# A change to a kernel

A Trainium2 kernel in Tile for eight cores. Each change is traced through the code before it is run; then its result is given, and at the end why.

## The inputs

From the reference program:

~~~python
kernel_name = 'mk_adaln_d1_jaxref_r8_09cd5b'
_drawn_inputs = setup_float32
def setup_float32(seed: int=0):
    np.random.seed(seed)
    _w = jnp.asarray
    def _L0_attn_setup():
        import jax, jax.numpy as jnp
        import numpy as np
        D = 128
        key = jax.random.key(0)
        ks = jax.random.split(key, 7)
        s = 1.0 / np.sqrt(D)
        return {'x': jax.random.normal(ks[0], (4, 256, D), dtype=jnp.float32), 'Wq': jax.random.uniform(ks[1], (D, D), jnp.float32, -s, s), 'bq': jax.random.uniform(ks[2], (D,), jnp.float32, -s, s), 'Wk': jax.random.uniform(ks[3], (D, D), jnp.float32, -s, s), 'bk': jax.random.uniform(ks[4], (D,), jnp.float32, -s, s), 'Wv': jax.random.uniform(ks[5], (D, D), jnp.float32, -s, s), 'bv': jax.random.uniform(ks[6], (D,), jnp.float32, -s, s)}
    _L0_attn_in = _L0_attn_setup()
    def _L0_ffn_setup():
        import jax, jax.numpy as jnp
        import numpy as np
        EMBED_DIM = 128
        HIDDEN_DIM = 512
        NUM_EXPERTS = 8
        TOP_K = 2
        key = jax.random.key(0)
        ks = jax.random.split(key, 4)
        std1 = float(np.sqrt(2.0 / EMBED_DIM))
        std2 = float(np.sqrt(2.0 / HIDDEN_DIM))
        x = jax.random.normal(ks[0], (1, 256, EMBED_DIM), dtype=jnp.float32)
        w_router = jax.random.normal(ks[1], (EMBED_DIM, NUM_EXPERTS), dtype=jnp.float32) * 0.02
        w1 = jax.random.normal(ks[2], (NUM_EXPERTS, EMBED_DIM, HIDDEN_DIM), dtype=jnp.float32) * std1
        b1 = jnp.zeros((NUM_EXPERTS, HIDDEN_DIM), dtype=jnp.float32)
        w2 = jax.random.normal(ks[3], (NUM_EXPERTS, HIDDEN_DIM, EMBED_DIM), dtype=jnp.float32) * std2
        b2 = jnp.zeros((NUM_EXPERTS, EMBED_DIM), dtype=jnp.float32)
        return {'x': x, 'w_router': w_router, 'w1': w1, 'b1': b1, 'w2': w2, 'b2': b2}
    _L0_ffn_in = _L0_ffn_setup()
    _L0_c = _w((lambda *s: np.random.randn(*s).astype(np.float32) * 0.05)(4, 128))
    _L0_wmod = _w((lambda *s: np.random.randn(*s).astype(np.float32) * 0.05)(128, 6 * 128) * 128 ** (-0.5))
    _d = {'L0_attn_x': _L0_attn_in['x'], 'L0_attn_Wq': _L0_attn_in['Wq'], 'L0_attn_bq': _L0_attn_in['bq'], 'L0_attn_Wk': _L0_attn_in['Wk'], 'L0_attn_bk': _L0_attn_in['bk'], 'L0_attn_Wv': _L0_attn_in['Wv'], 'L0_attn_bv': _L0_attn_in['bv'], 'L0_ffn_w_router': _L0_ffn_in['w_router'], 'L0_ffn_w1': _L0_ffn_in['w1'], 'L0_ffn_b1': _L0_ffn_in['b1'], 'L0_ffn_w2': _L0_ffn_in['w2'], 'L0_ffn_b2': _L0_ffn_in['b2'], 'L0_c': _L0_c, 'L0_wmod': _L0_wmod}
    _x0 = _d['L0_attn_x']
    _d['L0_attn_x'] = jax.random.normal(jax.random.fold_in(jax.random.key(0), 1), (4, 1024, 128), dtype=_x0.dtype)
    del _x0
    return _d
def setup_float32(seed=0):
    import zlib
    import numpy as np
    out = dict(_drawn_inputs(seed))
    spreads = {'L0_ffn_b1': (0.0, 0.8), 'L0_ffn_b2': (0.0, 0.8)}
    factors = {'L0_attn_bq': 3.924, 'L0_attn_bk': 8.0, 'L0_attn_bv': 3.66}
    for name, (base, spread) in spreads.items():
        noise = np.random.default_rng([zlib.crc32(name.encode()), seed]).standard_normal(out[name].shape)
        drawn = base * np.exp(spread * noise) if base else spread * noise
        out[name] = jnp.asarray(drawn.astype(out[name].dtype))
    for name, factor in factors.items():
        out[name] = (out[name] * factor).astype(out[name].dtype)
    return out
def setup_inputs():
    return {k: jnp.asarray(v).astype(jnp.bfloat16) for k, v in setup_float32(0).items()}
~~~

## The kernel

This version passes the check below.

~~~python
from contextlib import ExitStack
import concourse.bass as bass
from concourse import mybir
from concourse.libnrt import (
    PhysicalAddress,
    get_dma_mask_from_physical,
    logical_to_physical_core_id,
)
ACT = mybir.ActivationFunctionType
ALU = mybir.AluOpType
AX = mybir.AxisListType
BF16 = mybir.dt.bfloat16
F32 = mybir.dt.float32
U32 = mybir.dt.uint32
P = 128
D = 128
E = 8
H = 512
NC = 8
T = 4
ARMS = 256
PAIRS = ((0, 2), (2, 2))
Q = 64
A = 16
PIECES = 3
NT = 2 * T
NEAR = 4
def input_shard_spec():
    batch = ("core_a", "core_b")
    return {
        "L0_attn_x": (batch, None, None),
        "L0_c": (batch, None),
    }
def _send_plan(arm):
    rank = arm.logical % NC
    node = arm.node_id_4
    base = arm.logical - rank
    phys = [logical_to_physical_core_id(base + r, node, trn_type="TRN2") for r in range(NC)]
    masks = [get_dma_mask_from_physical(phys[r], phys[0]) for r in range(NC)]
    return rank, PhysicalAddress.from_phys(phys[0], node_id=node), masks
def kernel(tc, ins, outs):
    nc = tc.nc
    out = outs[0]
    x = ins["L0_attn_x"]
    ET = mybir.EngineType
    with ExitStack() as ctx:
        const = ctx.enter_context(tc.sbuf_pool(name="const", bufs=1))
        work = ctx.enter_context(tc.sbuf_pool(name="work", bufs=2))
        gpool = ctx.enter_context(tc.sbuf_pool(name="gpool", bufs=6))
        psT = ctx.enter_context(tc.psum_pool(name="psT", bufs=2))
        psM = ctx.enter_context(tc.psum_pool(name="psM", bufs=2))
        def big():
            return psS.tile([P, 1024], F32, name="big", tag="big")
        def stt(dtype=F32):
            return psT.tile([P, 512], dtype, name="stt", tag="stt")
        def mid(dtype=F32):
            return psM.tile([P, 512], dtype, name="mid", tag="mid")
        front = ExitStack()
        attn = ExitStack()
        ps1 = front.enter_context(tc.psum_pool(name="ps1", bufs=1))
        ps_t = [ps1.tile([P, 512], BF16, name=f"ps_t{g}", tag=f"t{g}") for g in range(3)]
        ps_x = mid()
        ps_g = ps1.tile([P, 512], F32, name="ps_g")
        whole = [const.tile([P, n, 2 * D], BF16, name=f"every{i}") for i, n in enumerate((NC, 4, 4))]
        for ev in whole:
            nc.vector.memset(ev[:].bitcast(U32), 0)
        every = [ev[:] for ev in whole]
        with tc.manual_schedule():
            junk = const.tile([P, 512], BF16, name="junk")
            nc.gpsimd.memset(junk[:], 0.5)
            ident = const.tile([P, P], BF16, name="ident")
            nc.gpsimd.memset(ident[:], 1.0)
            nc.gpsimd.affine_select(
                out=ident[:], in_=ident[:], compare_op=ALU.is_equal, fill=0.0, base=0,
                pattern=[[-1, P]], channel_multiplier=1,
            )
            epst = const.tile([P, 1], F32, name="epst")
            nc.gpsimd.memset(epst[:], 1e-5)
            one4 = const.tile([P, 4], F32, name="one4")
            nc.gpsimd.memset(one4[:, 0:4:2], 0.0)
            nc.gpsimd.memset(one4[:, 1:4:2], 1.0)
            unfold = const.tile([P, P], BF16, name="unfold")
            nc.gpsimd.tensor_copy(out=unfold[:], in_=ident[:])
            nc.gpsimd.memset(unfold[0:1, :], -1.0)
            nc.gpsimd.memset(unfold[:, 0:1], 0.0)
            ones0 = const.tile([P, P], BF16, name="ones0")
            nc.gpsimd.memset(ones0[:], 0.0)
            nc.gpsimd.memset(ones0[:, 0:1], 1.0)
            e0 = const.tile([1, P], BF16, name="e0")
            nc.gpsimd.memset(e0[:], 0.0)
            nc.gpsimd.memset(e0[:, 0:1], 1.0)
            xn = const.tile([P, NT, D], BF16, name="xn")
            nc.gpsimd.memset(xn[:, :, 0:1], 1.0)
            gqk = const.tile([P, D], BF16, name="gqk")
            nc.gpsimd.memset(gqk[:, 0:1], 0.0)
            eidx = const.tile([P, E], F32, name="eidx")
            nc.gpsimd.iota(eidx[:], pattern=[[1, E]], base=0, channel_multiplier=0,
                           allow_small_or_imprecise_dtypes=True)
            tmask = const.tile([P, T], F32, name="tmask")
            nc.gpsimd.memset(tmask[:], 1.0)
            for base, sign in ((0, 1), (E - 1, -1)):
                nc.gpsimd.affine_select(
                    out=tmask[:], in_=tmask[:], compare_op=ALU.is_ge, fill=0.0, base=base,
                    pattern=[[-E * sign, T]], channel_multiplier=sign,
                )
            mhalf = const.tile([P, 2], F32, name="mhalf")
            nc.gpsimd.memset(mhalf[:], -0.5)
            fix = const.tile([P, 2], F32, name="fix")
            nc.gpsimd.memset(fix[:, 0:1], 1.0)
            nc.gpsimd.memset(fix[:, 1:2], 0.0)
            nc.gpsimd.memset(fix[0:1, 0:1], 0.0)
            nc.gpsimd.memset(fix[0:1, 1:2], 1.0)
            vt = const.tile([P, NT, D + 1], BF16, name="vt")
            nc.gpsimd.memset(vt[:, :, D : D + 1], 1.0)
        cc = ctx.enter_context(
            tc.collective(replica_groups=[list(range(NC))], shared_outs=[ev[:] for ev in whole], sems=4)
        )
        recv = cc.sems
        with tc.manual_schedule():
            nc.scalar.preload_act_table_set("natural_log_exp_and_others")
            xs = const.tile([P, 2, T, D], BF16, name="xs")
            x_v = x.rearrange("b (h p j) d -> (b p) h j d", h=2, p=P, j=T)
            nc.sync.dma_start(out=xs[:, 0], in_=x_v[:, 0])
            nc.scalar.dma_start(out=xs[:, 1], in_=x_v[:, 1])
            ccol = const.tile([P, 1], BF16, name="ccol")
            nc.sync.dma_start(out=ccol[:], in_=ins["L0_c"].rearrange("b d -> d b"))
            wmod = const.tile([P, 6, D], BF16, name="wmod")
            nc.scalar.dma_start(out=wmod[:], in_=ins["L0_wmod"].rearrange("k (s d) -> k s d", s=6))
            wq = const.tile([P, D], BF16, name="wq")
            nc.sync.dma_start(out=wq[:], in_=ins["L0_attn_Wq"][:, :])
            wk = const.tile([P, D], BF16, name="wk")
            nc.scalar.dma_start(out=wk[:], in_=ins["L0_attn_Wk"][:, :])
            wv = const.tile([P, D], BF16, name="wv")
            nc.sync.dma_start(out=wv[:], in_=ins["L0_attn_Wv"][:, :])
            bq = const.tile([P, 1], BF16, name="bq")
            nc.sync.dma_start(out=bq[:], in_=ins["L0_attn_bq"].rearrange("(d o) -> d o", o=1))
            bv = const.tile([1, D], BF16, name="bv")
            nc.sync.dma_start(out=bv[:], in_=ins["L0_attn_bv"].rearrange("(o d) -> o d", o=1))
            half_pe = nc.tensor.partition_id() % 2
            w1 = const.tile([P, E, P, 4], BF16, name="w1")
            w2 = const.tile([P, E, 4, D], BF16, name="w2")
            wr = const.tile([P, E], BF16, name="wr")
            b1 = const.tile([P, E, 4], BF16, name="b1")
            b1r = const.tile([1, 2, H], BF16, name="b1r")
            for g in range(0, E, 2):
                nc.sync.dma_start(
                    out=w1[:, g : g + 2],
                    in_=ins["L0_ffn_w1"][g : g + 2].rearrange("e d (p c) -> d e p c", p=P),
                )
                nc.sync.dma_start(
                    out=w2[:, g : g + 2],
                    in_=ins["L0_ffn_w2"][g : g + 2].rearrange("e (p c) d -> p e c d", p=P),
                )
                if g == 0:
                    nc.sync.dma_start(out=b1r[:], in_=ins["L0_ffn_b1"].rearrange("(o e) h -> o e h", o=1)[:, 0:2])
                    nc.sync.dma_start(out=wr[:], in_=ins["L0_ffn_w_router"][:, :])
                    nc.sync.dma_start(out=b1[:], in_=ins["L0_ffn_b1"].rearrange("e (p c) -> p e c", p=P))
                    rank_sp = nc.sync.partition_id()
                    half = rank_sp % 2
                    xo = const.tile([P, T, D], BF16, name="xo")
                    x_own = x[:, bass.ds(half * (T * P), T * P), :]
                    nc.sync.dma_start(
                        out=xo[:, 0:2], in_=x_own.rearrange("b (p j) d -> (b p) j d", p=P)[:, 0:2]
                    )
                    for j in range(2):
                        for h in range(2):
                            nc.sync.dma_start(
                                out=xo[j * Q : (j + 1) * Q, 2 + h],
                                in_=x_own.rearrange("o (a h b j) d -> (o b) a h j d", a=A, b=4, h=2)[:, :, h, 2 + j],
                            )
            ce = const.tile([P, 1], F32, name="ce")
            nc.scalar.activation(out=ce[:], in_=ccol[:], func=ACT.Exp, scale=-1.0)
            xt = xs[:].rearrange("p h j d -> p (h j) d")
            st = const.tile([P, NT, 6], F32, name="st")
            mv1 = const.tile([P, NT, 2], F32, name="mv1")
            rstd = const.tile([P, NT], F32, name="rstd")
            lnv = const.tile([P, NT], F32, name="lnv")
            scol = const.tile([P, 1], BF16, name="scol")
            def bn(t):
                nc.vector.bn_stats(out=st[:, t], in_=xt[:, t])
            def aggr(t):
                nc.vector.bn_aggr(out=mv1[:, t], in_=st[:, t])
            def inv_std(g):
                s = slice(g * 4, g * 4 + 4)
                nc.scalar.activation(out=lnv[:, s], in_=mv1[:, s, 1], func=ACT.Ln, bias=epst[:])
                nc.scalar.activation(out=rstd[:, s], in_=lnv[:, s], func=ACT.Exp, scale=-0.5)
            nmr3 = const.tile([P, 1], F32, name="nmr3")
            def warm(k, n=512, dst=None):
                dst = ps_x if dst is None else dst
                for _ in range(k):
                    nc.tensor.matmul(dst[:, 0:n], lhsT=junk[:, 0:P], rhs=junk[:, 0:n], start=True, stop=True)
            warm(6)
            ps_w = mid()
            ps_v = stt()
            mqk = const.tile([P, D], BF16, name="mqk")
            uq = const.tile([P, 1], F32, name="uq")
            wvT = const.tile([P, D], BF16, name="wvT")
            ps_m = stt()
            bn(0)
            for t in range(1, 5):
                bn(t)
                aggr(t - 1)
            inv_std(0)
            nc.vector.tensor_scalar(out=ce[:], in0=ce[:], scalar1=1.0, scalar2=None, op0=ALU.add)
            bn(5)
            aggr(4)
            nc.vector.reciprocal(out=ce[:], in_=ce[:])
            bn(6)
            aggr(5)
            nc.vector.tensor_tensor(out=scol[:], in0=ccol[:], in1=ce[:], op=ALU.mult)
            bn(7)
            aggr(6)
            nc.vector.scalar_tensor_tensor(
                out=nmr3[:], in0=mv1[:, 3, 0:1], scalar=-1.0, in1=rstd[:, 3:4], op0=ALU.mult, op1=ALU.mult
            )
            aggr(7)
            nc.tensor.matmul(ps_w[:, 0:128], lhsT=wq[:], rhs=wk[:], start=True, stop=True)
            for i, s in enumerate((0, 1, 3, 4)):
                nc.tensor.matmul(ps_m[:, i : i + 1], lhsT=wmod[:, s], rhs=scol[:], start=True, stop=True)
            for i, s in enumerate((2, 5)):
                nc.tensor.matmul(ps_g[:, i * D : i * D + D], lhsT=scol[:].to_broadcast([P, P]), rhs=wmod[:, s],
                                 start=True, stop=True)
            nc.tensor.matmul(ps_v[:, 0:128], lhsT=wv[:], rhs=ident[:], start=True, stop=True)
            nc.scalar.copy(out=mqk[:], in_=ps_w[:, 0:128])
            inv_std(1)
            warm(1)
            nc.tensor.matmul(ps_w[:, 128:129], lhsT=wk[:], rhs=bq[:], start=True, stop=True)
            nc.scalar.copy(out=uq[:], in_=ps_w[:, 128:129])
            modc = const.tile([P, 4], F32, name="modc")
            gsg = const.tile([P, 2, D], F32, name="gsg")
            gab = const.tile([P, 2, D], F32, name="gab")
            gate = const.tile([P, 2, D], F32, name="gate")
            def gate_op(step, i=0):
                raw = ps_g[:, i * D : i * D + D]
                if step == 0:
                    nc.vector.tensor_scalar(
                        out=gsg[:, i], in0=raw, scalar1=0.0, scalar2=-0.5, op0=ALU.is_ge, op1=ALU.add
                    )
                elif step == 1:
                    nc.vector.scalar_tensor_tensor(
                        out=gab[:, i], in0=raw, scalar=4.0, in1=gsg[:, i], op0=ALU.mult, op1=ALU.mult
                    )
                else:
                    nc.vector.scalar_tensor_tensor(
                        out=gate[:, i], in0=gab[:, i], scalar=0.5, in1=gsg[:, i], op0=ALU.max, op1=ALU.mult
                    )
            uT = const.tile([P, NT, P], BF16, name="uT")
            groups = ((0, 4), (4, 2), (6, 2))
            def xn_tile(t):
                if t == 3:
                    nc.scalar.activation(
                        out=xn[:, t, 1:D], in_=xt[:, t, 1:D], func=ACT.Identity, scale=rstd[:, t : t + 1],
                        bias=nmr3[:],
                    )
                else:
                    eng = nc.gpsimd if t == 7 else nc.vector
                    eng.tensor_scalar(
                        out=xn[:, t, 1:D], in0=xt[:, t, 1:D], scalar1=mv1[:, t, 0:1],
                        scalar2=rstd[:, t : t + 1], op0=ALU.subtract, op1=ALU.mult,
                    )
                g = 0 if t < 4 else (t - 4) // 2 + 1
                i = t - groups[g][0]
                nc.tensor.transpose(ps_t[g][:, i * P : (i + 1) * P], xn[:, t], ident[:])
            def untranspose(g):
                t0, n = groups[g]
                dst = uT[:, t0 : t0 + n]
                src = ps_t[g][:, 0 : n * P].rearrange("p (j t) -> p j t", j=n)
                if g < 2:
                    nc.scalar.copy(out=dst, in_=src)
                else:
                    nc.vector.tensor_copy(out=dst, in_=src)
            lmod = const.tile([P, P], BF16, name="lmod")
            nqk = const.tile([P, D], BF16, name="nqk")
            for t in range(8):
                xn_tile(t)
                if t == 0:
                    nc.vector.tensor_tensor(out=modc[:], in0=ps_m[:, 0:4], in1=one4[:], op=ALU.add)
                if t == 1:
                    nc.vector.tensor_scalar(
                        out=lmod[:, 1:P], in0=unfold[:, 1:P], scalar1=modc[:, 1:2], scalar2=None, op0=ALU.mult
                    )
                    nc.vector.tensor_copy(out=lmod[:, 0:1], in_=modc[:, 0:1])
                    nc.tensor.matmul(ps_m[:, 128:256], lhsT=mqk[:], rhs=lmod[:], start=True, stop=True)
                if t == 3:
                    nc.scalar.activation(
                        out=nqk[:, 0:1], in_=ps_m[:, 128:129], func=ACT.Identity, bias=uq[:]
                    )
                    nc.scalar.copy(out=nqk[:, 1:D], in_=ps_m[:, 129:256])
                    untranspose(0)
                if t == 4:
                    nc.tensor.matmul(ps_m[:, 257:384], lhsT=nqk[:], rhs=lmod[:, 1:P], start=True, stop=True)
                if t == 5:
                    untranspose(1)
                    nc.scalar.copy(out=wvT[:], in_=ps_v[:, 0:128])
                warm(1, 128)
            lmod2 = const.tile([P, P], BF16, name="lmod2")
            nc.gpsimd.tensor_scalar(
                out=lmod2[:, 1:P], in0=unfold[:, 1:P], scalar1=modc[:, 3:4], scalar2=None, op0=ALU.mult
            )
            nc.gpsimd.tensor_copy(out=lmod2[:, 0:1], in_=modc[:, 2:3])
            wrm = const.tile([P, 2, E], F32, name="wrm")
            wrs = const.tile([P, 2, 2, E], BF16, name="wrs")
            wrp = const.tile([P, 2, E], BF16, name="wrp")
            b1z = const.tile([P, E - 2, H], BF16, name="b1z")
            for i in (0, 4, 5):
                nc.gpsimd.memset(b1z[:, i].bitcast(U32), 0)
            nc.sync.dma_start(out=b1z[0:1], in_=ins["L0_ffn_b1"].rearrange("(o e) h -> o e h", o=1)[:, 2:8])
            b2 = const.tile([P, D], BF16, name="b2")
            nc.gpsimd.memset(b2[:].bitcast(U32), 0)
            nc.sync.dma_start(
                out=b2[0 : T * E],
                in_=ins["L0_ffn_b2"].rearrange("(o e) d -> o e d", o=1).to_broadcast([T, E, D]),
            )
            wtb = const.tile([P, P], BF16, name="wtb")
            nc.gpsimd.memset(wtb[:].bitcast(U32), 0)
            gate_op(0)
            nc.vector.tensor_copy(out=gqk[:, 1:D], in_=ps_m[:, 257:384])
            untranspose(2)
            uTf = uT[:].rearrange("p t q -> p (t q)")
            ps_q0, ps_q1 = mid(), mid()
            nc.tensor.matmul(ps_q0[:, 0:P], lhsT=gqk[:], rhs=uTf[:, bass.ds(half_pe * (T * P), P)],
                             start=True, stop=True)
            nc.tensor.matmul(ps_q1[:, 0:P], lhsT=gqk[:], rhs=uTf[:, bass.ds(half_pe * (T * P) + P, P)],
                             start=True, stop=True)
            for h in range(2):
                nc.tensor.matmul(
                    ps_q1[:, (1 + h) * P : (2 + h) * P], lhsT=gqk[:],
                    rhs=uTf[:, bass.ds(half_pe * (T * P) + 2 * P, 2 * P)].rearrange(
                        "p (j a h b) -> p h j b a", j=2, a=A, b=4
                    )[:, h],
                    start=True, stop=True,
                )
            nc.tensor.matmul(ps_v[:, 128:256], lhsT=lmod[:], rhs=wvT[:], start=True, stop=False)
            nc.tensor.matmul(ps_v[:, 128:256], lhsT=e0[:], rhs=bv[:], start=False, stop=True)
            qT = const.tile([P, T * P], BF16, name="qT")
            nc.vector.tensor_copy(out=qT[:, 0:P], in_=ps_q0[:, 0:P])
            gate_op(1)
            gate_op(2)
            nc.scalar.copy(out=qT[:, P:512], in_=ps_q1[:, 0 : 3 * P])
            nc.scalar.copy(out=gate[:, 1], in_=ps_g[:, D : 2 * D])
            x1 = const.tile([P, T, D], F32, name="x1")
            h2T = const.tile([P, T, P], BF16, name="h2T")
            u2T = const.tile([P, T, P], BF16, name="u2T")
            w1p = const.tile([P, 5, P, 4], BF16, name="w1p")
            pss, pTs, pso = {}, {}, {}
            s2 = const.tile([P, T, 9], F32, name="s2")
            nc.gpsimd.memset(s2[:, :, 6:8], 0.0)
            mv = const.tile([P, T, 2], F32, name="mv")
            xd = const.tile([P, T, D], F32, name="xd")
            dn = const.tile([P, T], F32, name="dn")
            r2 = const.tile([P, T], F32, name="r2")
            rs = const.tile([P, T], F32, name="rs")
            nmx = const.tile([P, T], BF16, name="nmx")
            def scores(t):
                ps_s = pss[t] = big()
                for g in range(2):
                    nc.tensor.matmul(
                        ps_s[:, g * 512 : (g + 1) * 512], lhsT=qT[:, t * P : (t + 1) * P],
                        rhs=uTf[:, g * 512 : (g + 1) * 512], start=True, stop=True,
                    )
                nc.vector.tensor_reduce(
                    out=nmx[:, t : t + 1], in_=ps_s[:], axis=AX.X, op=ALU.max, negate=True
                )
            def max_row(t):
                row = mid() if t < 2 else pss[t]
                nc.tensor.matmul(row[:, 0:P], lhsT=nmx[:, t : t + 1].to_broadcast([P, P]), rhs=ident[:],
                                 start=True, stop=True)
                nc.scalar.copy(out=qT[0:1, t * P : (t + 1) * P], in_=row[0:1, 0:P])
            pst = {}
            def scores_t(t, gs=(0, 1)):
                if t >= 2 and 0 in gs:
                    wide = big()
                    for g in range(2):
                        pst[t, g] = wide[:, g * 512 : (g + 1) * 512]
                for g in gs:
                    if t < 2:
                        pst[t, g] = stt()[:]
                    for k in range(4):
                        nc.tensor.matmul(pst[t, g][:, k * P : (k + 1) * P], lhsT=uT[:, g * 4 + k],
                                         rhs=qT[:, t * P : (t + 1) * P], start=True, stop=True)
            def exps(t, g):
                if g == 0:
                    pTs[t] = work.tile([P, NT, P], BF16, name="pT", tag="pT")
                nc.scalar.activation(
                    out=pTs[t][:, g * 4 : g * 4 + 4].rearrange("p t q -> p (t q)"), in_=pst[t, g], func=ACT.Exp
                )
            def attend(t, kts=range(NT)):
                if kts[0] == 0:
                    pso[t] = mid()
                ps_o = pso[t]
                for kt in kts:
                    nc.tensor.matmul(
                        ps_o[:, 0 : D + 1], lhsT=pTs[t][:, kt], rhs=vt[:, kt], start=(kt == 0), stop=(kt == NT - 1)
                    )
            def ln2(t, steps):
                c = slice(t, t + 1)
                for step in steps:
                    if step == "x":
                        nc.vector.scalar_tensor_tensor(
                            out=xd[:, t], in0=xo[:, t], scalar=pso[t][:, D : D + 1], in1=pso[t][:, 0:D],
                            op0=ALU.mult, op1=ALU.add,
                        )
                    elif step == "d":
                        nc.vector.tensor_copy(out=dn[:, c], in_=pso[t][:, D : D + 1])
                    elif step == "e":
                        nc.vector.scalar_tensor_tensor(
                            out=s2[:, t, 8:9], in0=dn[:, c], scalar=1e-5 * D, in1=dn[:, c], op0=ALU.mult, op1=ALU.mult
                        )
                    elif step == "s":
                        nc.vector.bn_stats(out=s2[:, t, 0:6], in_=xd[:, t])
                    elif step == "a":
                        nc.vector.bn_aggr(out=mv[:, t], in_=s2[:, t])
                        nc.gpsimd.tensor_tensor(out=r2[:, c], in0=mv[:, t, 1:2], in1=mhalf[:, 0:1], op=ALU.pow)
                    else:
                        xn2 = work.tile([P, D], BF16, name="xn2", tag="xn2")
                        nc.vector.tensor_scalar(
                            out=xn2[:], in0=xd[:, t], scalar1=mv[:, t, 0:1], scalar2=r2[:, c],
                            op0=ALU.subtract, op1=ALU.mult,
                        )
                        bank = stt()
                        ps_h[t] = bank[:, 0 : P // 2].bitcast(BF16)
                        ps_l[0] = bank[:, P : P + T * E]
                        nc.tensor.transpose(ps_h[t], xn2[:], ident[:])
            ps_h, ps_l = {}, [None]
            def ln2_out(t):
                nc.vector.tensor_scalar(
                    out=u2T[:, t], in0=ps_h[t],
                    scalar1=fix[:, 0:1], scalar2=fix[:, 1:2], op0=ALU.mult, op1=ALU.add,
                )
            def ln2_mod(t):
                nc.vector.tensor_scalar(
                    out=h2T[:, t], in0=ps_h[t],
                    scalar1=modc[:, 3:4], scalar2=modc[:, 2:3], op0=ALU.mult, op1=ALU.add,
                )
            FOLDED = (0, 1, 2, 6, 7)
            ps_f = {}
            w1pf = w1p[:].rearrange("p e h c -> p e (h c)")
            def fold_up(e, bank):
                ps_f[e] = bank[:, 0:512]
                biased = e == 2
                nc.tensor.matmul(ps_f[e], lhsT=lmod2[:], rhs=w1[:, e].rearrange("p h c -> p (h c)"),
                                 start=True, stop=not biased)
                if biased:
                    nc.tensor.matmul(ps_f[e], lhsT=ident[:], rhs=b1z[:, 0], start=False, stop=True)
            def fold_out(e):
                if e < 3:
                    nc.scalar.copy(out=w1pf[:, e], in_=ps_f[e])
                else:
                    nc.vector.tensor_tensor(out=w1pf[:, e - 3], in0=ps_f[e], in1=b1z[:, e - 2], op=ALU.add)
            def bias_up(e):
                nc.gpsimd.tensor_tensor(out=w1pf[0:1, e], in0=w1pf[0:1, e], in1=b1r[:, e], op=ALU.add)
            front.close()
            psS = attn.enter_context(tc.psum_pool(name="psS", bufs=2, reuse_waits="tile"))
            gbb = const.tile([P, D], BF16, name="gbb")
            b2g = const.tile([P, T, D], BF16, name="b2g")
            w2g = const.tile([P, E, 4, D], BF16, name="w2g")
            def gate_w2(e, cs=range(4)):
                for c in cs:
                    nc.gpsimd.tensor_tensor(out=w2g[:, e, c], in0=w2[:, e, c], in1=gbb[:], op=ALU.mult)
            wvg = const.tile([P, D], BF16, name="wvg")
            nc.vector.tensor_tensor(out=wvg[:], in0=ps_v[:, 128:256], in1=gate[:, 0], op=ALU.mult)
            scores(0)
            fold_up(0, mid())
            fold_out(0)
            scores(1)
            ps_vv = [stt() for _ in range(2)]
            for t in range(NT):
                nc.tensor.matmul(ps_vv[t // 4][:, (t % 4) * P : (t % 4 + 1) * P], lhsT=uT[:, t], rhs=wvg[:],
                                 start=True, stop=True)
            for g in range(2):
                if g == 1:
                    max_row(0)
                nc.scalar.copy(
                    out=vt[:, g * 4 : g * 4 + 4, 0:D], in_=ps_vv[g][:].rearrange("p (t d) -> p t d", t=4)
                )
            for i in range(2):
                nc.gpsimd.tensor_scalar(
                    out=wrm[:, i], in0=wr[:], scalar1=modc[:, 3 - i : 4 - i], scalar2=None, op0=ALU.mult
                )
            nc.gpsimd.tensor_copy(out=wrs[:, 0], in_=wrm[:])
            nc.gpsimd.tensor_tensor(out=wrs[:, 1], in0=wrm[:], in1=wrs[:, 0], op=ALU.subtract)
            nc.gpsimd.tensor_scalar(
                out=gsg[:, 1], in0=gate[:, 1], scalar1=0.0, scalar2=-0.5, op0=ALU.is_ge, op1=ALU.add
            )
            nc.gpsimd.tensor_tensor(out=gab[:, 1], in0=gate[:, 1], in1=gsg[:, 1], op=ALU.mult)
            nc.gpsimd.tensor_scalar(
                out=gab[:, 1], in0=gab[:, 1], scalar1=4.0, scalar2=0.5, op0=ALU.mult, op1=ALU.max
            )
            nc.gpsimd.tensor_tensor(out=gbb[:], in0=gab[:, 1], in1=gsg[:, 1], op=ALU.mult)
            gate_w2(0)
            bias_up(0)
            scores(2)
            scores_t(0)
            exps(0, 0)
            max_row(1)
            scores(3)
            exps(0, 1)
            scores_t(1, (0,))
            max_row(2)
            exps(1, 0)
            attend(0, range(4))
            scores_t(1, (1,))
            exps(1, 1)
            attend(0, range(4, NT))
            ps_r = pso[0][:, 256 : 256 + E]
            for k in range(4):
                nc.tensor.matmul(ps_r, lhsT=(unfold, ones0)[k // 2][:], rhs=wrs[:, k % 2, k // 2],
                                 start=(k == 0), stop=(k == 3))
            scores_t(2, (0,))
            max_row(3)
            scores_t(2, (1,))
            exps(2, 0)
            exps(2, 1)
            attend(1)
            scores_t(3)
            exps(3, 0)
            exps(3, 1)
            fold_up(1, big())
            fold_out(1)
            nc.scalar.preload_act_table_set("gelu_apprx_tanh_and_others")
            order = (
                "x0 d0 s0 y0 e0 a0 w0 y1 x1 d1 s1 e1 a1 w1 b1 P2 n0 p3 q3 n1 x2 d2 F2 g0 g1 s2 e2 a2 x3 d3"
            ).split()
            for step in order:
                k, t = step[0], int(step[1])
                if k == "y":
                    if t == 0:
                        nc.vector.tensor_copy(out=wrp[:, 0], in_=ps_r)
                    else:
                        nc.vector.tensor_tensor(out=wrp[:, 1], in0=ps_r, in1=wrp[:, 0], op=ALU.subtract)
                    continue
                if k == "b":
                    bias_up(t)
                    continue
                if k == "w":
                    gate_w2(1 + t // 4, (t % 4,))
                    continue
                if k in "Ppq":
                    attend(t, {"P": range(NT), "p": range(4), "q": range(4, NT)}[k])
                elif k == "F":
                    fold_up(t, mid())
                    fold_out(t)
                elif k == "g":
                    ln2_out(t)
                else:
                    ln2(t, k)
            mine = [const.tile([P, 2, D], BF16, name=f"mine{i}") for i in range(2)]
            acc = const.tile([P, T, D], F32, name="acc")
            h2f = h2T[:].rearrange("p t q -> p (t q)")
            gts = {}
            u2f = u2T[:].rearrange("p t q -> p (t q)")
            def gt_of(u):
                if u not in gts:
                    gts[u] = gpool.tile([P, 4, T * P], BF16, name="gt", tag="gt")
                return gts[u]
            def up_part(u, part):
                e, t0, n = u
                gt = gt_of(u)
                w = n * P
                if e in FOLDED:
                    ps = psF.tile([P, 1024], F32, name="up", tag="up")
                    for c in range(4):
                        nc.tensor.matmul(ps[:, c * w : (c + 1) * w], lhsT=w1p[:, FOLDED.index(e), :, c],
                                         rhs=u2f[:, t0 * P : t0 * P + w], start=True, stop=True)
                    nc.scalar.activation(
                        out=gt[:, :, 0:w], in_=ps[:, 0 : 4 * w].rearrange("p (c q) -> p c q", c=4),
                        func=ACT.Gelu_apprx_tanh,
                    )
                    return
                ps = psF.tile([P, 1024], F32, name="up", tag="up")
                for i in range(2):
                    c = part * 2 + i
                    nc.tensor.matmul(ps[:, i * 512 : (i + 1) * 512], lhsT=w1[:, e, :, c],
                                     rhs=h2f[:], start=True, stop=True)
                for i in range(2):
                    c = part * 2 + i
                    nc.scalar.activation(
                        out=gt[:, c], in_=ps[:, i * 512 : (i + 1) * 512], func=ACT.Gelu_apprx_tanh,
                        bias=b1[:, e, c : c + 1],
                    )
            ps2 = {}
            def down(u, ts):
                e, t0, n = u
                if u not in ps2:
                    if e < 3 and t0 > 0:
                        ps2[u] = ps2[e, 0, n][2:]
                    else:
                        bank = mid() if e in (0, 3, 5, 6) else stt()
                        ps2[u] = [bank[:, t * P : (t + 1) * P] for t in range(T)]
                order = [(t, c) for t in ts for c in range(4)]
                for t, c in order:
                    nc.tensor.matmul(
                        ps2[u][t], lhsT=gts[u][:, c, t * P : (t + 1) * P],
                        rhs=w2g[:, e, c], start=(c == 0), stop=(c == 3),
                    )
            def combine(u):
                e, t0, n = u
                for t in range(n):
                    tt = t0 + t
                    nc.vector.scalar_tensor_tensor(
                        out=mine[tt // 2][:, tt % 2] if e == E - 1 else acc[:, tt], in0=ps2[u][t],
                        scalar=wt[:, tt, e : e + 1], in1=(x1 if e == 0 else acc)[:, tt],
                        op0=ALU.mult, op1=ALU.add,
                    )
            units = [(e, t0, n) for t0, n in PAIRS for e in (0, 1, 2)]
            units += [(e, 0, T) for e in (3, 4, 5)]
            tail = [(6, 0, 2), (7, 0, 2), (6, 2, 2)]
            units += tail
            attn.close()
            psF = ctx.enter_context(tc.psum_pool(name="psF", bufs=2, reuse_waits="tile"))
            slots = []
            for u in units:
                slots += [(u, 0)] if u[0] in FOLDED else [(u, 0), (u, 1)]
            up_part(*slots[0])
            up_part(*slots[1])
            fold_up(6, mid())
            ln2(3, "s")
            ln2(3, "e")
            ln2(3, "a")
            ln2(2, "n")
            ln2_mod(0)
            ln2_mod(1)
            up_part(*slots[2])
            ln2(3, "n")
            ln2_out(2)
            ln2_mod(2)
            ln2_out(3)
            down(units[0], (0, 1))
            for t in range(T):
                for i in range(2):
                    nc.tensor.matmul(ps_l[0][:, t * E : (t + 1) * E], lhsT=u2T[:, t], rhs=wrp[:, i],
                                     start=(i == 0), stop=(i == 1))
            nc.vector.reciprocal(out=rs[:], in_=dn[:])
            gate_w2(1, (2, 3))
            gate_w2(2)
            for t in range(T):
                nc.gpsimd.tensor_scalar(
                    out=x1[:, t], in0=xd[:, t], scalar1=rs[:, t : t + 1], scalar2=None, op0=ALU.mult
                )
            for e in range(3, 8):
                gate_w2(e)
                if e == 4:
                    nc.gpsimd.tensor_tensor(out=b2[:], in0=b2[:], in1=gbb[:], op=ALU.mult)
                    for t in range(T):
                        nc.gpsimd.tensor_scalar(
                            out=b2g[:, t], in0=b2[:], scalar1=tmask[:, t : t + 1], scalar2=None, op0=ALU.mult
                        )
            lg = const.tile([P, T, E], F32, name="lg")
            top = const.tile([P, T, E], F32, name="top")
            tix = const.tile([P, T, E], U32, name="tix")
            ld = const.tile([P, T, E], F32, name="ld")
            tif = const.tile([P, T, 2], F32, name="tif")
            mk = const.tile([P, 2, T, E], F32, name="mk")
            th = const.tile([P, T, E], F32, name="th")
            den = const.tile([P, T, E], F32, name="den")
            pe = const.tile([P, T, E], F32, name="pe")
            sm = const.tile([P, T], F32, name="sm")
            wt = const.tile([P, T, E], F32, name="wt")
            wT = const.tile([P, P], BF16, name="wT")
            def route_top():
                nc.vector.tensor_copy(out=lg[:], in_=ps_l[0].rearrange("p (t e) -> p t e", t=T))
                ln2_mod(3)
                for t in range(T):
                    nc.vector.max(out=top[:, t], in_=lg[:, t])
                nc.vector.tensor_tensor(
                    out=ld[:], in0=lg[:], in1=top[:, :, 0:1].to_broadcast([P, T, E]), op=ALU.subtract
                )
                for t in range(T):
                    nc.vector.max_index(out=tix[:, t], in_max=top[:, t], in_values=lg[:, t])
            def route_weights():
                nc.scalar.activation(out=th[:], in_=ld[:], func=ACT.Tanh, scale=0.5)
                fold_out(7)
                nc.vector.tensor_copy(out=tif[:], in_=tix[:, :, 0:2])
                nc.vector.tensor_scalar(out=den[:], in0=th[:], scalar1=-1.0, scalar2=1.0, op0=ALU.mult, op1=ALU.add)
                eb = eidx[:].rearrange("p (o e) -> p o e", o=1).to_broadcast([P, T, E])
                def mask(k):
                    nc.vector.tensor_tensor(
                        out=mk[:, k], in0=eb, in1=tif[:, :, k : k + 1].to_broadcast([P, T, E]), op=ALU.is_equal
                    )
                mask(0)
                nc.vector.reciprocal(out=den[:], in_=den[:])
                mask(1)
                nc.vector.scalar_tensor_tensor(
                    out=pe[:], in0=th[:], scalar=1.0, in1=den[:], op0=ALU.add, op1=ALU.mult
                )
                nc.vector.tensor_tensor(out=mk[:, 0], in0=mk[:, 0], in1=mk[:, 1], op=ALU.add)
                nc.vector.tensor_reduce(out=sm[:], in_=pe[:], axis=AX.X, op=ALU.add)
                nc.vector.tensor_tensor(out=pe[:], in0=pe[:], in1=mk[:, 0], op=ALU.mult)
                nc.vector.reciprocal(out=sm[:], in_=sm[:])
                nc.vector.tensor_tensor(
                    out=wt[:], in0=pe[:], in1=sm[:].rearrange("p (t o) -> p t o", o=1).to_broadcast([P, T, E]),
                    op=ALU.mult,
                )
                nc.vector.tensor_copy(out=wtb[:, 0 : T * E], in_=wt[:].rearrange("p t e -> p (t e)"))
                fold_out(6)
            def finish_unit(u):
                e = u[0]
                if e < 3:
                    if u == units[5]:
                        for e in range(3):
                            combine((e,) + PAIRS[0])
                            combine((e,) + PAIRS[1])
                    return
                if e == 3:
                    nc.vector.tensor_copy(out=wT[:], in_=ps_wt[:, 0:P])
                if e == 4:
                    nc.vector.tensor_tensor(
                        out=acc[:], in0=ps_b[0][:].rearrange("p (t d) -> p t d", t=T), in1=acc[:], op=ALU.add
                    )
                combine(u)
            ps_b = []
            def bias_down():
                ps_b.append(stt())
                for t in range(T):
                    nc.tensor.matmul(ps_b[0][:, t * P : (t + 1) * P], lhsT=wT[:], rhs=b2g[:, t],
                                     start=True, stop=True)
            late = None
            for k, (u, part) in enumerate(slots[:12]):
                if k == 1:
                    route_weights()
                if k == 8:
                    ps_wt = mid(BF16)
                    nc.tensor.transpose(ps_wt[:, 0:P], wtb[:], ident[:])
                if k == 0:
                    route_top()
                for j in ((3,), (4,), (5,), (6,), (7,), (8,), ())[k] if k < 7 else (k + 2,):
                    up_part(*slots[j])
                if late:
                    down(late, (2, 3))
                    finish_unit(late)
                    late = None
                if u[0] in FOLDED:
                    if k == 0:
                        fold_up(7, stt())
                    else:
                        down(u, (0, 1)[: u[2]])
                    finish_unit(u)
                elif part == 1:
                    if u[0] == 4:
                        bias_down()
                    down(u, (0, 1))
                    ps2[u[0], 0, 2] = ps2[u]
                    late = u
            u6, u7, u6b = tail
            combine((5, 0, 2))
            up_part(u6b, 0)
            down(u6, (0, 1))
            combine(u6)
            down(u7, (0, 1))
            combine(u7)
            last = [(7, 2, 1), (7, 3, 1)]
            ps_w7 = psF.tile([P, 1024], F32, name="up", tag="up")
            for i, u in enumerate(last):
                gt = gt_of(u)
                for c in range(4):
                    nc.tensor.matmul(ps_w7[:, i * 512 + c * P : i * 512 + (c + 1) * P], lhsT=w1p[:, FOLDED.index(7), :, c],
                                     rhs=u2f[:, u[1] * P : (u[1] + 1) * P], start=True, stop=True)
            for i, u in enumerate(last):
                nc.scalar.activation(
                    out=gts[u][:, :, 0:P], in_=ps_w7[:, i * 512 : (i + 1) * 512].rearrange("p (c q) -> p c q", c=4),
                    func=ACT.Gelu_apprx_tanh,
                )
            for e in (5, 6, 7):
                for t in (2, 3):
                    u = (e, t, 1)
                    src = {5: late, 6: u6b, 7: u}[e]
                    gt = gts[src][:, :, (t - src[1]) * P : (t - src[1] + 1) * P]
                    if (e, t) == (7, 3):
                        bank = psF.tile([P, 1024], F32, name="up", tag="up")
                    else:
                        bank = mid() if (e, t) in ((5, 3), (6, 2)) else stt()
                    ps2[u] = [bank[:, 0:P]]
                    for c in range(4):
                        nc.tensor.matmul(ps2[u][0], lhsT=gt[:, c], rhs=w2g[:, e, c], start=(c == 0), stop=(c == 3))
                    combine(u)
        out_v = out.rearrange("b (h p j) d -> p (b h) (j d)", h=2, p=P)
        left, right = slice(0, 2 * D), slice(2 * D, 4 * D)
        def send(i, rank, pa, mask, sem):
            def to(ap):
                return bass.Dst(ap, rid=pa.rid, pnc=pa.pnc, write_sem=sem.sem)
            if i == 0:
                moves = [(mine[0][:].rearrange("p t d -> p (t d)"), every[0][:, rank])]
            else:
                moves = [
                    (mine[1][j * Q + b * A : j * Q + (b + 1) * A, i - 1],
                     every[i][rank * A : (rank + 1) * A, b, j * D : (j + 1) * D])
                    for j in range(2) for b in range(4)
                ]
            cc.remote_dma_fused([
                bass.RemoteDMATransfer(
                    dma_engine_mask=mask, pieces=[([bass.Src(src)], [to(dst)]) for src, dst in moves],
                )
            ])
        parts = ((0, 1, NEAR, recv[0]), (0, NEAR, NC, recv[3]), (1, 0, NC, recv[1]), (2, 0, NC, recv[2]))
        def await_part(masks, i, lo, hi, sem):
            total = sum(bin(m).count("1") for m in masks[lo:hi])
            cc.wait_inc(sem, total, acquire=[every[i][:, lo:hi] if i == 0 else every[i]])
        for arm in tc.SwitchCoreId([mybir.EngineType.Pool], n=ARMS):
            rank, pa, masks = _send_plan(arm)
            if rank == 0:
                cc.wait_entry_barrier(synchronizes=[ev[:] for ev in whole])
                for part in parts[:2]:
                    await_part(masks, *part)
            else:
                for i in range(PIECES):
                    send(i, rank, pa, masks[rank], recv[3] if i == 0 and rank >= NEAR else recv[i])
        with tc.If(rank_sp == 0):
            nc.sync.dma_start(out=out_v[:, 0, left], in_=mine[0][:].rearrange("p t d -> p (t d)"))
            for _, lo, hi, _ in parts[:2]:
                nc.sync.dma_start(out=out_v[:, lo:hi, left], in_=every[0][:, lo:hi])
        for arm in tc.SwitchCoreId([mybir.EngineType.Pool], n=ARMS):
            rank, pa, masks = _send_plan(arm)
            if rank == 0:
                for i in (1, 2):
                    send(i, 0, pa, masks[0], recv[i])
                for part in parts[2:]:
                    await_part(masks, *part)
        with tc.If(rank_sp == 0):
            for i in (1, 2):
                nc.sync.dma_start(
                    out=out.rearrange("b (r h c j) d -> (b r) h c (j d)", c=4, h=2, j=4)[:, i - 1, :, right],
                    in_=every[i],
                )
~~~

## The check

Each version is built for the chip and then run in the instruction-level simulator with its race detector on. The run must end, and the outputs must be finite and agree with the reference within bounds. A version can fail by a data race, a semaphore race, a deadlock, NaN or inf, wrong values, a read of memory that it has not written, or a refusal by the build. The simulator fills memory that was never written with NaN and refuses most reads of bytes that still belong to an earlier tile. Tile gives a tile its slot at its first write; tiles of one tag take their slots in the order in which the code first writes them, while other ready work may be reordered; a deadlock over slots is found when the kernel is built.

## Change 1, to the kernel above

~~~diff
--- before.py
+++ after.py
@@ -22,6 +22,7 @@
 PAIRS = ((0, 2), (2, 2))
 Q = 64
 A = 16
+B = 32
 PIECES = 3
 NT = 2 * T
 NEAR = 4
@@ -96,13 +97,6 @@
             eidx = const.tile([P, E], F32, name="eidx")
             nc.gpsimd.iota(eidx[:], pattern=[[1, E]], base=0, channel_multiplier=0,
                            allow_small_or_imprecise_dtypes=True)
-            tmask = const.tile([P, T], F32, name="tmask")
-            nc.gpsimd.memset(tmask[:], 1.0)
-            for base, sign in ((0, 1), (E - 1, -1)):
-                nc.gpsimd.affine_select(
-                    out=tmask[:], in_=tmask[:], compare_op=ALU.is_ge, fill=0.0, base=base,
-                    pattern=[[-E * sign, T]], channel_multiplier=sign,
-                )
             mhalf = const.tile([P, 2], F32, name="mhalf")
             nc.gpsimd.memset(mhalf[:], -0.5)
             fix = const.tile([P, 2], F32, name="fix")
@@ -302,14 +296,13 @@
             wrs = const.tile([P, 2, 2, E], BF16, name="wrs")
             wrp = const.tile([P, 2, E], BF16, name="wrp")
             b1z = const.tile([P, E - 2, H], BF16, name="b1z")
-            for i in (0, 4, 5):
+            for i in (4, 5):
                 nc.gpsimd.memset(b1z[:, i].bitcast(U32), 0)
             nc.sync.dma_start(out=b1z[0:1], in_=ins["L0_ffn_b1"].rearrange("(o e) h -> o e h", o=1)[:, 2:8])
             b2 = const.tile([P, D], BF16, name="b2")
-            nc.gpsimd.memset(b2[:].bitcast(U32), 0)
             nc.sync.dma_start(
-                out=b2[0 : T * E],
-                in_=ins["L0_ffn_b2"].rearrange("(o e) d -> o e d", o=1).to_broadcast([T, E, D]),
+                out=b2[:],
+                in_=ins["L0_ffn_b2"].rearrange("(o e) d -> o e d", o=1).to_broadcast([P // E, E, D]),
             )
             wtb = const.tile([P, P], BF16, name="wtb")
             nc.gpsimd.memset(wtb[:].bitcast(U32), 0)
@@ -437,11 +430,11 @@
             w1pf = w1p[:].rearrange("p e h c -> p e (h c)")
             def fold_up(e, bank):
                 ps_f[e] = bank[:, 0:512]
-                biased = e == 2
+                biased = e in (1, 2)
                 nc.tensor.matmul(ps_f[e], lhsT=lmod2[:], rhs=w1[:, e].rearrange("p h c -> p (h c)"),
                                  start=True, stop=not biased)
                 if biased:
-                    nc.tensor.matmul(ps_f[e], lhsT=ident[:], rhs=b1z[:, 0], start=False, stop=True)
+                    nc.tensor.matmul(ps_f[e], lhsT=e0[:], rhs=b1r[:, 1] if e == 1 else b1z[0:1, 0], start=False, stop=True)
             def fold_out(e):
                 if e < 3:
                     nc.scalar.copy(out=w1pf[:, e], in_=ps_f[e])
@@ -452,7 +445,6 @@
             front.close()
             psS = attn.enter_context(tc.psum_pool(name="psS", bufs=2, reuse_waits="tile"))
             gbb = const.tile([P, D], BF16, name="gbb")
-            b2g = const.tile([P, T, D], BF16, name="b2g")
             w2g = const.tile([P, E, 4, D], BF16, name="w2g")
             def gate_w2(e, cs=range(4)):
                 for c in cs:
@@ -519,7 +511,7 @@
             fold_out(1)
             nc.scalar.preload_act_table_set("gelu_apprx_tanh_and_others")
             order = (
-                "x0 d0 s0 y0 e0 a0 w0 y1 x1 d1 s1 e1 a1 w1 b1 P2 n0 p3 q3 n1 x2 d2 F2 g0 g1 s2 e2 a2 x3 d3"
+                "x0 d0 s0 y0 e0 a0 w0 y1 x1 d1 s1 e1 a1 w1 w2 w3 w4 P2 n0 p3 q3 n1 x2 d2 F2 g0 g1 s2 e2 a2 x3 d3"
             ).split()
             for step in order:
                 k, t = step[0], int(step[1])
@@ -631,8 +623,7 @@
                     nc.tensor.matmul(ps_l[0][:, t * E : (t + 1) * E], lhsT=u2T[:, t], rhs=wrp[:, i],
                                      start=(i == 0), stop=(i == 1))
             nc.vector.reciprocal(out=rs[:], in_=dn[:])
-            gate_w2(1, (2, 3))
-            gate_w2(2)
+            gate_w2(2, (1, 2, 3))
             for t in range(T):
                 nc.gpsimd.tensor_scalar(
                     out=x1[:, t], in0=xd[:, t], scalar1=rs[:, t : t + 1], scalar2=None, op0=ALU.mult
@@ -641,10 +632,6 @@
                 gate_w2(e)
                 if e == 4:
                     nc.gpsimd.tensor_tensor(out=b2[:], in0=b2[:], in1=gbb[:], op=ALU.mult)
-                    for t in range(T):
-                        nc.gpsimd.tensor_scalar(
-                            out=b2g[:, t], in0=b2[:], scalar1=tmask[:, t : t + 1], scalar2=None, op0=ALU.mult
-                        )
             lg = const.tile([P, T, E], F32, name="lg")
             top = const.tile([P, T, E], F32, name="top")
             tix = const.tile([P, T, E], U32, name="tix")
@@ -691,7 +678,7 @@
                     out=wt[:], in0=pe[:], in1=sm[:].rearrange("p (t o) -> p t o", o=1).to_broadcast([P, T, E]),
                     op=ALU.mult,
                 )
-                nc.vector.tensor_copy(out=wtb[:, 0 : T * E], in_=wt[:].rearrange("p t e -> p (t e)"))
+                nc.vector.tensor_copy(out=wtb[:].rearrange("p (t e) -> p t e", t=T)[:, :, 0:E], in_=wt[:])
                 fold_out(6)
             def finish_unit(u):
                 e = u[0]
@@ -712,7 +699,8 @@
             def bias_down():
                 ps_b.append(stt())
                 for t in range(T):
-                    nc.tensor.matmul(ps_b[0][:, t * P : (t + 1) * P], lhsT=wT[:], rhs=b2g[:, t],
+                    nc.tensor.matmul(ps_b[0][:, t * P : (t + 1) * P], lhsT=wT[t * B : t * B + E, :],
+                                     rhs=b2[t * B : t * B + E, :],
                                      start=True, stop=True)
             late = None
             for k, (u, part) in enumerate(slots[:12]):
~~~

### Trace

1. The diff, hunk by hunk.
 - `B = 32`: a new module constant.
 - `tmask` and its memset and two `affine_select` calls go.
 - `b1z`: the memset of plane 0 goes; planes 4 and 5 keep theirs.
 - `b2`: the memset goes; the DMA fills 128 partitions by broadcasting `P // E` = 16 copies.
 - `fold_up`: bias by matmul for e = 1 and 2, with `e0` and a one-row rhs.
 - The `b2g` tile goes.
 - `order`: `b1` goes; `w2 w3 w4` are added.
 - `gate_w2(1, (2, 3))` and `gate_w2(2)` become `gate_w2(2, (1, 2, 3))`.
 - The four `b2g` masking operations go.
 - `wtb` is written at columns 32t to 32t+7.
 - `bias_down`: four matmuls on 8-partition slices of `wT` and `b2`, into the `stt` bank `ps_b[0]`.

2. Names. Does any line still read `tmask` or `b2g`? `tmask` was read only in the removed `affine_select` calls and masking loop, and `b2g` only in `bias_down`, which now names `b2`. No line assigns another `B`, so the constant holds at the call.

3. `b1z` plane 0. The old read was `rhs=b1z[:, 0]` over 128 partitions, which needed the memset. The new read is `b1z[0:1, 0]`, one row. The DMA `out=b1z[0:1]` writes all six planes of that row from experts 2 to 7, so plane 0 is expert 2. `fold_out` reads `b1z[:, e - 2]` for e = 6 and 7, which are planes 4 and 5, both cleared and then loaded in row 0. Unwritten bytes of plane 0 have no reader.

4. `fold_up`. For e = 1: out is [128, 512] F32, one bank; `lhsT=e0[:]` is [1, 128] and `b1r[:, 1]` is [1, 512], so K is 1 on partition 0 for both. `e0` is zero except column 0, so the product adds the bias to row 0 only. `ident` with a zeroed `b1z` did the same for e = 2. The first matmul has `start=True, stop=False` and the second `start=False, stop=True`, so the group adds. For e = 1 the row was formerly added by `bias_up(1)`; that step is out of `order`, so the bias is not counted twice. `bias_up(0)` remains for e = 0, and e = 0 is not in `(1, 2)`. `b1r` was filled by its DMA in the weight loop, under that name. Is a K = 128 matmul followed by a K = 1 matmul into one bank a row-tile hazard? The first occupies all four row groups, including the one of the second, so these are not two disjoint row tiles of one tiling mode.

5. `gate_w2`. Steps `w0` to `w3` run `gate_w2(1, (0,))` to `(3,)`; `w4` has 4 // 4 = 1, hence `gate_w2(2, (0,))`. Then `gate_w2(2, (1, 2, 3))`. Experts 1 and 2 each get four planes once. `w2` and `gbb` are written earlier, and the first `down` of expert 1 comes later in the code. Counts agree.

6. `b2`. The source after the broadcast is [16, 8, 128], 128 rows; partition p holds expert p mod 8. The removed memset leaves no gap because the DMA covers every partition. `b2 *= gbb` runs on GpSimd over SBUF operands [128, 128], in place with identical addresses. Rows 32t to 32t+7 hold experts 0 to 7, since 32t is a multiple of 8.

7. `wtb` and `wT`. The view `(t e)` with t = 4 gives e = 32; the slice `0:E` writes columns 0-7, 32-39, 64-71 and 96-103. The other columns keep the memset zero. The transpose puts token tile t, expert e, on partition 32t + e of `ps_wt`, and `nc.vector.tensor_copy(out=wT[:], in_=ps_wt[:, 0:P])` copies all 128 rows. Slice `wT[t * B : t * B + E, :]` is [8, 128], rhs `b2[t * B : t * B + E, :]` is [8, 128], and out is [128, 128]. The sum over 8 partitions is sum over e of wt[q, t, e] times gated b2[e], the value the masked form gave. The numbers are right if the four writes land intact.

8. Is the operand start legal? lhsT and rhs of each matmul share starts 0, 32, 64 and 96. The Trainium skill's TensorE page gives 0/32/64/96 as the tile positions, with the row following from where the operands start in SBUF. So t = 0 runs in row tile 0, t = 1 in row tile 32, t = 2 in 64 and t = 3 in 96, each 8 rows deep inside one 32-row strip.

9. What orders these four? They issue back to back on TensorE in `bias_down`:
 - t = 0: `ps_b[0][:, 0:128]`, row group 0.
 - t = 1: columns 128-255, row group 1.
 - t = 2: columns 256-383, row group 2.
 - t = 3: columns 384-511, row group 3.
 `stt()` gives [128, 512] F32, 2 KiB a partition, exactly one bank, and each output covers all 128 partitions, so all four quadrants. The columns are disjoint, but the bank and quadrants are the same. The kernel formerly used K = 128 for each, so every matmul held all row groups.

10. Does queue order suffice? The TensorE page says matmuls in different row groups run concurrently in the array, starting about 4 ns apart, while one of 128 columns takes over 50 ns. So t = 0 and t = 1 stream into one bank together. The Trainium skill's PSUM page states that different row tiles are not able to access the same PSUM bank at the same time, that software must synchronise them, and that such a pair at four or more fp32 columns raised `PSUM_COLLISION`. Here each has 128 columns.

11. Does Tile place a wait? All four are TensorE matmuls, so they get queue order and no semaphore, and that order is enough only outside different row tiles of one tiling mode in one bank and quadrant. No printed line puts a wait or other work between the loop's trips, and no separate PSUM tile is taken per t. The suspicion follows through to an unordered bank access between t and t + 1, for three neighbouring pairs.

12. Neighbours and slots. `ps_b.append(stt())` takes the tag once as before. Before the loop stand `up_part` matmuls in `psF` banks, and after it `down(u, (0, 1))` with K = 128 in another bank, so no further pair arises there. SBUF use falls.

13. Weighing. Values, names, coverage of `b2`, `b1z` and `wtb`, and the `w` counts all close. The one fault is in `bias_down`: four row tiles writing one bank with nothing to hold them apart, on every schedule since the loop issues them consecutively. The forecast is a PSUM bank conflict; the remaining doubt is whether the check reports this pair, as the arithmetic itself is right.

Verdict before the run: it fails with a data race (chance of passing: 12 in 100).

### Result

The version failed with a data race.

~~~text
concourse.bass_interp.WorkerRaceCondition: Worker process crashed during simulation: 1 (exit code 1), 2 (exit code 1), 3 (exit code 1), 4 (exit code 1), 5 (exit code 1), 6 (exit code 1), 7 (exit code 1), 8 (exit code 1)
Worker 1 raised bass_rust.PsumBankConflict: PSUM bank conflict (core 0): PE WRITE(stt_813) and the earlier PE WRITE(stt_813) both use PSUM bank 1, partitions 0-31, and nothing orders them: the earlier instruction is PE instruction #498 and engine PE is only synchronized with PE instructions through #472. PSUM collision: two Tensor Engine matmuls from different row tiles (stationary operands at SBUF partitions 0 and 32, tiling mode 32x128) write the same PSUM bank quadrant (partitions 0-127 and 0-127) without ordering. The PE array runs different row tiles of one tiling mode concurrently; on tr [cut]
Prior Instruction I-814 :  PE Matmult wait:S[Pool_88]>=67 out=[dt.float32@stt_813_set:[[512, 128], [1, 128]]] in=[dt.bfloat16@b2_317_set:[[128, 8], [1, 128]], dt.bfloat16@wT_652_set:[[128, 8], [1, 128]]] start_tensor_calc=True stop_tensor_calc=True tile_size=(32, 128) tile_position=(0, 0) ldweights=False  layer=timed_kernel
Current Instruction I-815 :  PE Matmult out=[dt.float32@stt_813_set+128:[[512, 128], [1, 128]]] in=[dt.bfloat16@b2_317_set+4096:[[128, 8], [1, 128]], dt.bfloat16@wT_652_set+4096:[[128, 8], [1, 128]]] start_tensor_calc=True stop_tensor_calc=True tile_size=(32, 128) tile_position=(32, 0) ldweights=False  layer=timed_kernel
Prior Instruction Traceback:
File "kernel.py", line 728, in kernel
bias_down()
File "kernel.py", line 702, in bias_down
nc.tensor.matmul(ps_b[0][:, t * P : (t + 1) * P], lhsT=wT[t * B : t * B + E, :],
~~~

## Trying a fix

Steps 9 to 11 found it. I-814 and I-815, both from `bias_down` at positions (0, 0) and (32, 0), write `stt_813`, bank 1, and PE is synchronized only through #472, before #498. One row tile must serve every t, so the transposes should put all weights at partition 0.

~~~diff
--- before.py
+++ after.py
@@ -644,5 +644,5 @@
             sm = const.tile([P, T], F32, name="sm")
             wt = const.tile([P, T, E], F32, name="wt")
-            wT = const.tile([P, P], BF16, name="wT")
+            wT = const.tile([B, T * P], BF16, name="wT")
             def route_top():
                 nc.vector.tensor_copy(out=lg[:], in_=ps_l[0].rearrange("p (t e) -> p t e", t=T))
@@ -690,5 +690,5 @@
                     return
                 if e == 3:
-                    nc.vector.tensor_copy(out=wT[:], in_=ps_wt[:, 0:P])
+                    nc.vector.tensor_copy(out=wT[:], in_=ps_wt[0:B, :])
                 if e == 4:
                     nc.vector.tensor_tensor(
@@ -700,6 +700,6 @@
                 ps_b.append(stt())
                 for t in range(T):
-                    nc.tensor.matmul(ps_b[0][:, t * P : (t + 1) * P], lhsT=wT[t * B : t * B + E, :],
-                                     rhs=b2[t * B : t * B + E, :],
+                    nc.tensor.matmul(ps_b[0][:, t * P : (t + 1) * P], lhsT=wT[0:E, t * P : (t + 1) * P],
+                                     rhs=b2[0:E, :],
                                      start=True, stop=True)
             late = None
@@ -709,5 +709,8 @@
                 if k == 8:
                     ps_wt = mid(BF16)
-                    nc.tensor.transpose(ps_wt[:, 0:P], wtb[:], ident[:])
+                    for t in range(T):
+                        nc.tensor.transpose(
+                            ps_wt[0:B, t * P : (t + 1) * P], wtb[:, t * B : (t + 1) * B], ident[:]
+                        )
                 if k == 0:
                     route_top()
~~~

All four bias matmuls now start at partition 0, hence one row tile in queue order. The four transposes read 128 partitions each and fill exactly the 512 BF16 columns of `ps_wt`, without another slot. `wT` grows from 256 to 1024 bytes a partition, no more than the change freed with `b2g`. Values stay the same. The new risk is the 32-column transpose, a shape the kernel has not used before, and a later fault hidden by the first. Chance of passing: 87 in 100.

The patched version passed the check.

The run confirms that the four transposes and the bias matmuls pass the check together; it was not run on a chip. The patch cures the fault and gives up the separate row tiles, with any overlap among them. "One row tile must serve every t" is too strong: a PSUM tile per t would also separate the banks. `b2` is still loaded and scaled on 128 partitions, though `rhs=b2[0:E, :]` reads 8; that could be trimmed.

## Why change 1 failed

The Trainium skill's page on PSUM decides the case: different row tiles may not access one bank at the same time, and software must synchronise them. The fault is real on the chip: that page gives a measured error 1004 for such pairs at four or more fp32 columns. In the first kernel `lhsT=wT[:]` had K = 128 and filled every row group.

The trace in hindsight. The forecast was right. Steps 8 to 11 decided it, and they hold. The result settles the doubt left in step 13, that the check reports a pair of matmuls on one engine. The arithmetic of step 7 was not run in that form, since the simulation stopped at the conflict; the patched version sums the same products from partitions 0 to 7 and passed. Step 4's mix of a K = 128 and a K = 1 matmul in one bank was not reported, and the patched version passed with `fold_up` unchanged.

To carry over. When matmuls run in different row tiles of one tiling mode, as when a full-depth matmul is cut into slices at partitions 0, 32, 64 and 96, check whether the outputs share a PSUM bank and quadrant; TensorE queue order does not separate such row tiles there.
